# A change to a kernel

A Trainium2 kernel in raw Bass. Each change is traced through the code before it is run; then its result is given, and at the end why.

## The inputs

From the reference program:

~~~python
kernel_name = 'mk_recurrent_d1_jaxref_r8_f9bd36'
~~~

The reference program's inputs, by name, type and shape:

~~~text
L0_attn_x: float32 [1, 2048, 128]
L0_attn_w_qkv: float32 [3072, 128]
L0_attn_w_fproj: float32 [64, 32]
L0_attn_b_fproj: float32 [64]
L0_attn_w_out: float32 [128, 1024]
L0_attn_b_out: float32 [128]
L0_ffn_router_w: float32 [128, 64]
L0_ffn_router_b: float32 [64]
L0_ffn_w1: float32 [64, 128, 32]
L0_ffn_b1: float32 [64, 32]
L0_ffn_w2: float32 [64, 32, 128]
L0_ffn_b2: float32 [64, 128]
L0_ffn_sw1: float32 [2, 128, 256]
L0_ffn_sb1: float32 [2, 256]
L0_ffn_sw2: float32 [2, 256, 128]
L0_ffn_sb2: float32 [2, 128]
~~~

## The kernel

This version passes the check below. Parts that the changes do not touch are left out, as marked.

~~~python
from contextlib import ExitStack
import numpy as np
import concourse.bass as bass
from concourse import mybir
F32 = mybir.dt.float32
F32R = mybir.dt.float32r
F16 = mybir.dt.float16
U32 = mybir.dt.uint32
ALU = mybir.AluOpType
ACT = mybir.ActivationFunctionType
AX = mybir.AxisListType
RMAX = bass.bass_isa.ReduceOp.absmax
P = 128
N = 2048
D = 128
NT = N // P
H = 16
DH = 64
PAIRS = H // 2
QC = 512
NQ = N // QC
QT = QC // P
STEPS = N // (2 * P)
UNITS = 2 * NQ
PAIR_STEPS = UNITS * STEPS
PF = 4
KC = N // 512
LEAD = 3
WCOLS = 5 * DH
E = 64
TOPK = 8
HID = 2560
NB = HID // P
NBR = 2048 // P
EPS = 1e-5
SCALE = DH ** -0.5
VW = 2 * DH + 2
OW = 2 * DH + 1
DMA = 16
MOVES = 18
MAX_AT = 2
PROJ_AT = (0, 3, 7, 9)
ROT_AT = (1, 5, 8, 11)
V_AT = (15, 23)
SPLIT_AT = 24
def dve_low(L):
    return 512 if 2 <= L % (NQ * STEPS) < 17 else 384
# ... lines 48 to 69 left out
PRE = head_items() + max_items(0) + [("turn_max", 0)] + max_items(1)[:2 * (STEPS - MAX_AT)]
A1 = len(PRE) + sum(len(items(0, s, False)) for s in range(STEPS))
AP = sum(len(items(U, s, False)) for U in range(1, UNITS + 1) for s in range(STEPS))
def program(nc, x, w_head, wqkv_all, wf, bf, four, cos, sin, w_out, b_out, rw, rb, w1, b1, w2, b2, sb2,
            expand, eye, out):
    ctx = ExitStack()
    with ctx:
        def sb(name, shape, dt, where=ctx):
            return where.enter_context(nc.sbuf_tensor(name, shape, dt))
        def sem(name):
            return ctx.enter_context(nc.semaphore(name))
        gate = sb("gate", [P, NT, D], F32)
        xh16 = sb("xh16", [P, N], F16)
        xl16 = sb("xl16", [P, N], F16)
        cos_sb = sb("cos_sb", [P, N], F32)
        sin_sb = sb("sin_sb", [P, N], F32)
        fenc = sb("fenc", [P, N], F32)
        eye_sb = sb("eye_sb", [P, P], F32)
        bout_sb = sb("bout_sb", [P, D], F32)
        wmax = sb("wmax", [P, 4], F32)
        early = ExitStack()
        x_sb = sb("x_sb", [P, NT, D], F32, early)
        xn = sb("xn", [P, NT, D], F32, early)
        x_hi = sb("x_hi", [P, N], F32R, early)
        x_lo = sb("x_lo", [P, N], F32R, early)
        stats = sb("stats", [P, NT, 6], F32, early)
        mv = sb("mv", [P, NT, 2], F32, early)
        rs = sb("rs", [P, 4, NT], F32, early)
        wqkv_sb = sb("wqkv_sb", [P, 3 * H * DH], F32, early)
        four_sb = sb("four_sb", [32, N], F32, early)
        wf_sb = sb("wf_sb", [32, P], F32, early)
        bf_sb = sb("bf_sb", [P, 1], F32, early)
        rw_sb = sb("rw_sb", [P, E], F32, early)
        rw_hi = sb("rw_hi", [P, E], F32R, early)
        rw_lo = sb("rw_lo", [P, E], F32R, early)
        rb_sb = sb("rb_sb", [P, E], F32, early)
        logit = sb("logit", [P, NT, E], F32, early)
# ... lines 107 to 110 left out
        cwt = sb("cwt", [P, NT, 2, E], F32, early)
        cw = sb("cw", [P, N], F32R, early)
        ex_in = sb("ex_in", [P, NBR, P], F32, early)
        ex = sb("ex", [P, NBR, P], F32R, early)
        w1_sb = sb("w1_sb", [P, HID], F32, early)
        w1_hi = sb("w1_hi", [P, HID], F32R, early)
        w1_lo = sb("w1_lo", [P, HID], F32R, early)
        b1_sb = sb("b1_sb", [P, NB], F32, early)
        w2_sb = sb("w2_sb", [P, NB, D], F32, early)
        b2_sb = sb("b2_sb", [P, D], F32, early)
        b2_hi = sb("b2_hi", [P, D], F32R, early)
        b2_lo = sb("b2_lo", [P, D], F32R, early)
        sb2_sb = sb("sb2_sb", [P, 2], F32, early)
        sb2_sum = sb("sb2_sum", [P, 1], F32, early)
        act_h = sb("act_h", [P, 2, 512], F32, early)
        hid = sb("hid", [P, 2, 512], F32, early)
        gate_t = sb("gate_t", [P, 512], F32, early)
        early.close()
# ... lines 129 to 153 left out
        ps_s = ctx.enter_context(nc.psum_tensor("ps_s", [P, 2, 2, 512], F32))
        ps_a = ctx.enter_context(nc.psum_tensor("ps_a", [P, 2, 512], F32))
        ps_o = ctx.enter_context(nc.psum_tensor("ps_o", [P, 2, 512], F32))
        ld_again = sem("ld_again")
        ld_x, ld_mlp, ld_pos = sem("ld_x"), sem("ld_mlp"), sem("ld_pos")
        dve_seq = sem("dve_seq")
        var_ready, std_ready = sem("var_ready"), sem("std_ready")
        xn_ready, xt_ready, x_split = sem("xn_ready"), sem("xt_ready"), sem("x_split")
        fenc_ready = sem("fenc_ready")
        wmax_ready, wvall_ready = sem("wmax_ready"), sem("wvall_ready")
        logit_ready, shifted, exps = sem("logit_ready"), sem("shifted"), sem("exps")
        cw_tok, cw_turned, cw_ready = sem("cw_tok"), sem("cw_turned"), sem("cw_ready")
        h_ready, c_ready, sil_ready = sem("h_ready"), sem("c_ready"), sem("sil_ready")
        hid_ready, y_done = sem("hid_ready"), sem("y_done")
        gate_sil, gate_turned, gate_done = sem("gate_sil"), sem("gate_turned"), sem("gate_done")
        w_loaded, w_high, w_split = sem("w_loaded"), sem("w_high"), sem("w_split")
# ... lines 170 to 179 left out
        MLP_LOADS = 13
# ... lines 181 to 184 left out
        def _(sp):
            sp.dma_start(x_sb[:], x[0].rearrange("(t p) d -> p t d", p=P)).then_inc(ld_x, DMA)
            sp.dma_start(eye_sb[:], eye).then_inc(ld_x, DMA)
            for dst, src in ((rw_sb, rw), (rb_sb, rb), (wf_sb, wf), (bf_sb, bf), (four_sb, four),
                             (wqkv_sb, wqkv_all), (w1_sb, w1), (b1_sb, b1), (ex_in, expand), (w2_sb, w2),
                             (b2_sb, b2), (sb2_sb, sb2), (bout_sb, b_out)):
                sp.dma_start(dst[:], src).then_inc(ld_mlp, DMA)
            sp.dma_start(cos_sb[:], cos).then_inc(ld_pos, DMA)
            sp.dma_start(sin_sb[:], sin).then_inc(ld_pos, DMA)
            sp.wait_ge(gate_done, 4)
            sp.dma_start(w_in[:], w_head[0]).then_inc(w_loaded, DMA)
            def move(first, end, a, chunks):
                sp.wait_ge(lo_done, chunks + end)
                c = slice(first * 512, end * 512)
                for dst, src, p0 in ((qm1[a][0:DH, c], qk_hi, 0), (qm1[a][DH:P, c], qk_lo, 0),
                                     (km1[a][0:DH, c], qk_hi, DH), (km1[a][DH:P, c], qk_hi, DH),
                                     (qm2[a][0:DH, c], qk_hi, 0), (km2[a][0:DH, c], qk_lo, DH)):
                    sp.dma_start(dst.bitcast(F32), src[p0:p0 + DH, c].bitcast(F32)).then_inc(moved, DMA)
            def max_row(U, consumed):
                a, qc = (U // NQ) % 2, U % NQ
                sp.wait_ge(aux_free, consumed)
                for part in range(2):
                    sp.dma_start(qm2[a][DH + part:DH + part + 1, qc * QC:(qc + 1) * QC].bitcast(F32)
# ... lines 208 to 244 left out
            sp.wait_ge(pl_dve, PAIRS * PAIR_STEPS)
            sp.wait_ge(pl_pool, PAIRS * PAIR_STEPS)
            sp.dma_start(x_again, x[0].rearrange("(t p) d -> p t d", p=P)).then_inc(ld_again, DMA)
            for c in range(NQ):
                sp.wait_ge(fin, c + 1)
                sp.dma_start(out_v[:, QT * c:QT * c + QT, :], o_sb[:, QT * c:QT * c + QT, :]).then_inc(stored, DMA)
            sp.wait_ge(stored, NQ * DMA)
        @block.tensor
        def _(pe):
            mm = nc.tensor.matmul
            def mm3(dst, s_hi, s_lo, m_hi, m_lo, start=True, stop=True):
                mm(dst, s_hi, m_hi, start=start, stop=False)
                mm(dst, s_lo, m_hi, start=False, stop=False)
                return mm(dst, s_hi, m_lo, start=False, stop=stop)
            pe.wait_ge(ld_x, 2 * DMA)
            for c in range(4):
                pe.wait_ge(xn_ready, c + 1)
                for i in range(4):
                    last = nc.tensor.transpose(ps_s[:, c // 2, c % 2, i * P:(i + 1) * P], xn[:, 4 * c + i, :], eye_sb[:])
                last.then_inc(xt_ready, 1)
            pe.wait_ge(x_split, 4)
            pe.wait_ge(ld_mlp, MLP_LOADS * DMA)
            for c in range(4):
                mm(ps_s[:, c // 2, c % 2, :], wf_sb[:], four_sb[:, c * 512:(c + 1) * 512], start=True, stop=True)\
                    .then_inc(fenc_ready, 1)
            pe.wait_ge(dve_seq, 1)
            for i in range(NT):
                dst = ps_o[:, i // 8, (i % 8) * E:(i % 8 + 1) * E]
# ... lines 273 to 276 left out
            pe.wait_ge(cw_tok, 1)
            for c in range(4):
                if c >= 2:
                    pe.wait_ge(cw_ready, c - 1)
                for i in range(4):
                    last = nc.tensor.transpose(ps_a[:, c % 2, i * P:(i + 1) * P], cwt[:, 4 * c + i, :, :], eye_sb[:])
                last.then_inc(cw_turned, 1)
            pe.wait_ge(cw_ready, 4)
            with pe.Fori(0, 4) as tc:
                tok = bass.ts(tc, 512)
                def down(j):
                    if j < NBR:
                        pe.wait_ge(hid_ready, tc * NBR + (j + 1))
                    else:
                        pe.wait_ge(sil_ready, tc * NB + (j + 1))
                    mm(ps_o[:, 0, :], w2_sb[:, j, :], hid[:, j % 2, :], start=False, stop=(j == NB - 1))\
                        .then_inc(y_done, 1)
                mm(ps_o[:, 0, :], b2_hi[:], cw[:, tok], start=True, stop=False)
                mm(ps_o[:, 0, :], b2_lo[:], cw[:, tok], start=False, stop=False)
                for j in range(NB):
                    if j >= 2:
                        pe.wait_ge(sil_ready, tc * NB + (j - 1))
                    c = slice(j * P, (j + 1) * P)
                    mm3(ps_s[:, j % 2, 0, :], w1_hi[:, c], w1_lo[:, c], x_hi[:, tok], x_lo[:, tok]).then_inc(h_ready, 1)
                    if j < NBR:
                        mm(ps_s[:, j % 2, 1, :], ex[:, j, :], cw[:, tok], start=True, stop=True).then_inc(c_ready, 1)
                    if j >= 1:
                        down(j - 1)
                down(NB - 1)
                pe.wait_ge(gate_sil, tc + 1)
                for i in range(4):
                    last = nc.tensor.transpose(ps_a[:, 0, i * P:(i + 1) * P], gate_t[:, i * P:(i + 1) * P], eye_sb[:])
                last.then_inc(gate_turned, 1)
            pe.wait_ge(gate_done, 4)
            def aux(it, k, g, hn, wo_count, turned):
                kind, bank = it[0], k % 2
                dst = ps_a[:, bank, :]
                if k >= 2:
                    pe.wait_ge(aux_free, k - 1 + AP * g)
                if kind == "max":
                    _, U, qt, kc = it
                    a, qc = (U // NQ) % 2, U % NQ
                    if qc == 0 and qt == 0 and kc == 0:
                        pe.wait_ge(moved, DMA * MOVES * (U // NQ + 1) + 2 * DMA * MOVES * g)
                    q0 = qc * QC + qt * P
                    last = mm(dst, qm1[a][:, q0:q0 + P], km1[a][:, kc * 512:(kc + 1) * 512], start=True, stop=True)
                elif kind == "turn_max":
                    U = it[1]
                    pe.wait_ge(max_ready, U + 1 + UNITS * g)
                    last = mm(ps_a[0:QT, bank, 0:P], max_n[:, U % 2, :], eye_sb[:], start=True, stop=True)
                elif kind in ("proj", "rot"):
                    if it == ("proj", 0):
                        pe.wait_ge(w_split, hn + 1)
                    w = slice(0, P) if kind == "proj" else slice(P, 2 * P)
                    t = slice(it[1] * 512, (it[1] + 1) * 512)
                    last = mm3(dst, w_hi[:, w], w_lo[:, w], xh16[:, t], xl16[:, t])
                elif kind == "v":
                    for i in range(8):
                        t = slice((8 * it[1] + i) * P, (8 * it[1] + i + 1) * P)
                        last = mm3(dst[:, i * DH:(i + 1) * DH], xh16[:, t], xl16[:, t], w_hi[:, 2 * P:], w_lo[:, 2 * P:])
                elif kind == "turn_o":
                    pe.wait_ge(o_ready, NQ + it[1] + 1 + UNITS * g)
                    for i in range(QT):
                        last = nc.tensor.transpose(dst[:, i * P:(i + 1) * P], o_sb[:, QT * it[1] + i, :], eye_sb[:])
                else:
                    pe.wait_ge(aux_free, turned + AP * g)
                    pe.wait_ge(wo_loaded, wo_count)
                    for i in range(QT):
                        last = mm(dst[:, i * P:(i + 1) * P], ot_sb[:, i * P:(i + 1) * P], wo_sb[:], start=True, stop=True)
                last.then_inc(aux_ready, 1)
            def scores(L, i, g):
                U = L // STEPS
# ... lines 349 to 361 left out
            def times_v(L, n, g):
                U = L // STEPS
# ... lines 364 to 385 left out
            def unit(U, g, k, last):
                turned = 0
                for s in range(STEPS):
                    L = U * STEPS + s
# ... lines 390 to 421 left out
        def _(act):
            act.wait_ge(var_ready, 1)
            nc.scalar.activation(rs[:, 1, :], rs[:, 0, :], ACT.Sqrt).then_inc(std_ready, 1)
            act.wait_ge(shifted, 1)
            nc.scalar.activation(prob[:], logit[:], ACT.Exp).then_inc(exps, 1)
            act.wait_ge(cw_ready, 4)
            with act.Fori(0, 4) as tc:
                for j in range(NB):
                    act.wait_ge(h_ready, tc * NB + (j + 1))
                    if j < NBR:
                        if j >= 2:
                            act.wait_ge(hid_ready, tc * NBR + (j - 1))
                        dst = act_h[:, j % 2, :]
                    else:
                        act.wait_ge(y_done, tc * NB + (j - 1))
                        dst = hid[:, j % 2, :]
                    nc.scalar.activation(dst, ps_s[:, j % 2, 0, :], ACT.Silu, bias=b1_sb[:, j:j + 1]).then_inc(sil_ready, 1)
                act.wait_ge(y_done, tc * NB + NB)
                nc.scalar.activation(gate_t[:], ps_o[:, 0, :], ACT.Silu, bias=sb2_sum[:, 0:1]).then_inc(gate_sil, 1)
            act.wait_ge(gate_done, 4)
            def exp_step(L, g):
                act.wait_ge(s_ready, L + 1 + PAIR_STEPS * g)
                if L >= PF:
                    act.wait_ge(pl_dve, L - PF + 1 + PAIR_STEPS * g)
                    act.wait_ge(pl_pool, L - PF + 1 + PAIR_STEPS * g)
                if L >= 4:
                    act.wait_ge(pv_done, L - 3 + PAIR_STEPS * g)
                nc.scalar.activation(pf[:, L % PF, :].rearrange("p (i q) -> p i q", i=2), ps_s[:, L % 2, :, :],
                                     ACT.Exp, scale=SCALE)
                nc.scalar.activation(ph[:, L % 4, :].rearrange("p (i q) -> p i q", i=2), ps_s[:, L % 2, :, :],
                                     ACT.Exp, scale=SCALE).then_inc(probs_ready, 1)
            def high_part(c, hn, first):
                if c == 0 and not first:
                    act.wait_ge(moved, DMA * MOVES * hn)
# ... lines 456 to 462 left out
            def unit(U, g, last):
                for s in range(STEPS):
                    L = U * STEPS + s
# ... lines 466 to 484 left out
        def _(dve):
            V = nc.vector
            seq = [0]
            def link(ins):
                seq[0] += 1
                ins.then_inc(dve_seq, 1)
                dve.wait_ge(dve_seq, seq[0])
            dve.wait_ge(ld_mlp, MLP_LOADS * DMA)
            V.tensor_copy(rw_hi[:], rw_sb[:]).then_inc(w_high, 1)
            dve.wait_ge(w_high, 1)
            link(V.tensor_tensor(rw_lo[:], rw_sb[:], rw_hi[:].bitcast(F32), ALU.subtract))
            dve.wait_ge(ld_x, 2 * DMA)
            for i in range(NT):
                st = V.bn_stats(stats[:, i, :], x_sb[:, i, :])
# ... lines 499 to 501 left out
            link(st)
            V.tensor_scalar(rs[:, 0, :], mv[:, :, 1], EPS, None, ALU.add).then_inc(var_ready, 1)
            dve.wait_ge(std_ready, 1)
            link(V.reciprocal(rs[:, 2, :], rs[:, 1, :]))
# ... lines 506 to 509 left out
            for i in range(NT):
                ins = V.tensor_scalar(xn[:, i, :], x_sb[:, i, :], mv[:, i, 0:1], rs[:, 1, i:i + 1], ALU.subtract, ALU.mult)
                if i % 4 == 3:
                    ins.then_inc(xn_ready, 1)
            for c in range(4):
                dve.wait_ge(xt_ready, c + 1)
                t = slice(c * 512, (c + 1) * 512)
                link(V.tensor_copy(x_hi[:, t], ps_s[:, c // 2, c % 2, :]))
                V.tensor_tensor(x_lo[:, t], ps_s[:, c // 2, c % 2, :], x_hi[:, t].bitcast(F32), ALU.subtract)
                link(V.tensor_copy(xh16[:, t], ps_s[:, c // 2, c % 2, :]))
                V.tensor_tensor(xl16[:, t], ps_s[:, c // 2, c % 2, :], xh16[:, t], ALU.subtract).then_inc(x_split, 1)
            link(V.tensor_copy(w1_hi[:], w1_sb[:]))
            V.tensor_tensor(w1_lo[:], w1_sb[:], w1_hi[:].bitcast(F32), ALU.subtract)
            V.tensor_copy(ex[:], ex_in[:])
            link(V.tensor_copy(b2_hi[:], b2_sb[:]))
            V.tensor_tensor(b2_lo[:], b2_sb[:], b2_hi[:].bitcast(F32), ALU.subtract)
            V.tensor_tensor(sb2_sum[:], sb2_sb[:, 0:1], sb2_sb[:, 1:2], ALU.add)
            for c in range(4):
                dve.wait_ge(fenc_ready, c + 1)
                V.tensor_scalar(fenc[:, c * 512:(c + 1) * 512], ps_s[:, c // 2, c % 2, :], bf_sb[:, 0:1], None, ALU.add)
            V.tensor_reduce(wmax[:, 0:1], wqkv_sb[:], AX.X, ALU.max, apply_absolute_value=True).then_inc(wmax_ready, 1)
            dve.wait_ge(logit_ready, 1)
            for b in range(2):
                ins = V.tensor_tensor(logit[:, 8 * b:8 * b + 8, :], ps_o[:, b, :].rearrange("p (t e) -> p t e", t=8),
# ... lines 534 to 551 left out
            for i in range(2):
                ins = V.tensor_tensor(cwt[:, :, i, :], logit[:], rstat[:, 4, :].unsqueeze(2).to_broadcast([P, NT, E]), ALU.mult)
            ins.then_inc(cw_tok, 1)
            for c in range(4):
                dve.wait_ge(cw_turned, c + 1)
                t = slice(c * 512, (c + 1) * 512)
                link(V.tensor_copy(cw[:, t], ps_a[:, c % 2, :]))
                V.tensor_tensor(cw[E:, t], ps_a[E:, c % 2, :], cw[E:, t].bitcast(F32), ALU.subtract).then_inc(cw_ready, 1)
            with dve.Fori(0, 4) as tc:
                for j in range(NBR):
                    dve.wait_ge(sil_ready, tc * NB + (j + 1))
                    dve.wait_ge(c_ready, tc * NBR + (j + 1))
                    if j >= 2:
                        dve.wait_ge(y_done, tc * NB + (j - 1))
                    V.tensor_tensor(hid[:, j % 2, :], ps_s[:, j % 2, 1, :], act_h[:, j % 2, :], ALU.mult)\
                        .then_inc(hid_ready, 1)
                dve.wait_ge(gate_turned, tc + 1)
                V.tensor_copy(gate[:, bass.ts(tc, 4), :], ps_a[:, 0, :].rearrange("p (t d) -> p t d", t=4))\
                    .then_inc(gate_done, 1)
            dve.wait_ge(gate_done, 4)
            dve.wait_ge(ld_pos, 2 * DMA)
            dve.wait_ge(wvall_ready, 1)
# ... lines 574 to 577 left out
            def split_weights(hn):
                dve.wait_ge(w_loaded, DMA * (hn + 1))
                V.tensor_scalar(w_hi[:], w_in[:], wmax[:, 3:4], None, ALU.mult).then_inc(w_high, 1)
                dve.wait_ge(w_high, hn + 2)
                V.scalar_tensor_tensor(out=w_lo[:], in0=w_in[:], scalar=wmax[:, 3:4], in1=w_hi[:],
                                       op0=ALU.mult, op1=ALU.subtract).then_inc(w_split, 1)
            def combine_max(U, g, k):
                dve.wait_ge(aux_free, k)
                V.tensor_reduce(max_n[:, U % 2, :], max_p[:, U % 2, :, :], AX.X, ALU.max, negate=True).then_inc(max_ready, 1)
            def low_probs(L, g):
                dve.wait_ge(probs_ready, L + 1 + PAIR_STEPS * g)
                c = slice(0, dve_low(L))
                V.tensor_tensor(pl[:, L % 4, c], pf[:, L % PF, c], ph[:, L % 4, c], ALU.subtract).then_inc(pl_dve, 1)
            def aux(it, k, g, hn, first, vpar):
                kind = it[0]
# ... lines 593 to 597 left out
                elif kind == "turn_max":
                    U = it[1]
# ... lines 600 to 631 left out
            def unit(U, g, k, last):
                hd = U // NQ
                hn = hd + 1 + 2 * g
                for s in range(STEPS):
                    L = U * STEPS + s
# ... lines 637 to 671 left out
            for it in (("turn_o", NQ - 1), ("out_proj", NQ - 1)):
                aux(it, k, PAIRS - 1, 0, False, 0)
                k += 1
            dve.wait_ge(ld_again, DMA)
            dve.wait_ge(aux_free, k + AP * (PAIRS - 1))
            for c in range(NQ):
# ... lines 678 to 681 left out
                link(V.tensor_tensor(s_acc[:, t, :], s_acc[:, t, :], gate[:, t, :], ALU.mult))
                V.tensor_tensor(o_sb[:, t, :], s_acc[:, t, :], x_again[:, t, :], ALU.add).then_inc(fin, 1)
        @block.gpsimd
        def _(pool):
            G = nc.gpsimd
            pool.wait_ge(wmax_ready, 1)
            G.partition_all_reduce(wmax[:, 1:2], wmax[:, 0:1], P, RMAX).then_inc(wvall_ready, 1)
            pool.wait_ge(wvall_ready, 1)
            pool.wait_ge(gate_done, 4)
            for a in range(2):
                G.memset(km2[a][DH:DH + 2, :].bitcast(F32), 1.0).then_inc(const_ready, 1)
                pool.wait_ge(const_ready, 2 * a + 1)
                G.memset(v_sb[a][:, :, DH:DH + 1], 1.0).then_inc(const_ready, 1)
                pool.wait_ge(const_ready, 2 * a + 2)
            def rope_add(c, hn, k):
                pool.wait_ge(aux_free, k)
                G.tensor_tensor(turn2[:, c % 2, :], turn2[:, c % 2, :], fenc[:, c * 512:(c + 1) * 512], ALU.add).then_inc(rope_a, 1)
                pool.wait_ge(rope_a, 4 * hn + c + 1)
                G.tensor_tensor(turn1[:, c % 2, :], turn1[:, c % 2, :], turn2[:, c % 2, :], ALU.add).then_inc(rope_sum, 1)
            def low_part(c, hn):
                pool.wait_ge(hi_done, 4 * hn + c + 1)
                G.tensor_tensor(qk_lo[:, c * 512:(c + 1) * 512], turn1[:, c % 2, :],
                                qk_hi[:, c * 512:(c + 1) * 512].bitcast(F32), ALU.subtract).then_inc(lo_done, 1)
# ... lines 705 to 718 left out
            def unit(U, g, k, last):
# ... lines 720 to 723 left out
                for s in range(STEPS):
                    L = U * STEPS + s
# ... lines 726 to 759 left out
def constants():
    freqs = (10000.0 ** (-np.arange(0, DH, 2, dtype=np.float64) / DH)).astype(np.float32)
    pos = np.arange(N, dtype=np.float32)[:, None]
    ang = (pos * freqs).astype(np.float64)
    cos = np.repeat(np.cos(ang), 2, axis=1).T.astype(np.float32)
    sin = np.repeat(np.sin(ang), 2, axis=1).T.astype(np.float32)
    sin[:DH // 2] *= -1
    ff = (pos * np.arange(1, 17, dtype=np.float32)).astype(np.float64)
    four = np.concatenate([np.sin(ff), np.cos(ff)], axis=1).T.astype(np.float32)
    expand = np.zeros((P, NBR, P), np.float32)
    for j in range(NBR):
        for c in range(P):
            expand[4 * j + c // 32, j, c] = expand[E + 4 * j + c // 32, j, c] = 1
    return {"cos": np.concatenate([cos, cos]), "sin": np.concatenate([sin, sin]), "four": four,
            "expand": expand, "eye": np.eye(P, dtype=np.float32)}
def kernel(**inputs):
# ... lines 776 to 783 left out
    w1 = _np.concatenate([i["ffn_w1"].transpose(1, 0, 2).reshape(D, -1), i["ffn_sw1"].transpose(1, 0, 2).reshape(D, -1)], axis=1)
    b1 = _np.concatenate([i["ffn_b1"].reshape(-1), i["ffn_sb1"].reshape(-1)]).reshape(NB, P).T
    w2 = _np.concatenate([i["ffn_w2"].reshape(-1, D), i["ffn_sw2"].reshape(-1, D)]).reshape(NB, P, D).transpose(1, 0, 2)
    wf = i["attn_w_fproj"].T
    bf = i["attn_b_fproj"][:, None]
    c = constants()
    arrays = {
# ... lines 791 to 793 left out
        "b_out": _np.tile(i["attn_b_out"], (P, 1)), "rw": i["ffn_router_w"],
        "rb": _np.tile(i["ffn_router_b"], (P, 1)), "w1": w1, "b1": b1, "w2": w2,
# ... lines 796 to 799 left out
    args = [nc.dram_tensor(k, v.shape, _mybir.dt.from_np(v.dtype), kind="ExternalInput").ap() for k, v in arrays.items()]
    args.append(nc.dram_tensor("out", (1, N, D), _mybir.dt.float32, kind="ExternalOutput").ap())
# ... lines 802 to 805 left out
~~~

## The check

Each version is built for the chip and then run in the instruction-level simulator with its race detector on. The run must end, and the outputs must be finite and agree with the reference within bounds. A version can fail by a data race, a semaphore race, a deadlock, NaN or inf, wrong values, a read of memory that it has not written, or a refusal by the build. The simulator fills memory that was never written with NaN and refuses most reads of bytes that still belong to an earlier tile. The race detector takes semaphore waits and drains, with what follows from them, as order. Queue order serves between TensorE's matmuls and transposes, except in the row-tile case below; on another engine it does not order a compute instruction's write after an earlier compute instruction's read, whatever the distance. It also counts as data races, when nothing orders them, two engines on one PSUM bank and 32-partition quadrant, reads included; two matmuls from different row tiles of one tiling mode into one bank and quadrant; and two Pool instructions in which different Q7 cores both read or both write the same 16 partitions, the cores being counted from each operand's start partition. A wait on an engine's compute instruction covers its earlier compute instructions. Most reads of SBUF or PSUM bytes last written under another tensor's name are refused, padding included.

## Change 1, to the kernel above

~~~diff
--- before.py
+++ after.py
@@ -32,6 +32,9 @@
 HID = 2560
 NB = HID // P
 NBR = 2048 // P
+NBS = NB - NBR
+SHARED = NQ * NBS
+DOWN = 3
 EPS = 1e-5
 SCALE = DH ** -0.5
 VW = 2 * DH + 2
@@ -88,15 +91,11 @@
         bout_sb = sb("bout_sb", [P, D], F32)
         wmax = sb("wmax", [P, 4], F32)
         early = ExitStack()
-        x_sb = sb("x_sb", [P, NT, D], F32, early)
-        xn = sb("xn", [P, NT, D], F32, early)
         x_hi = sb("x_hi", [P, N], F32R, early)
         x_lo = sb("x_lo", [P, N], F32R, early)
         stats = sb("stats", [P, NT, 6], F32, early)
         mv = sb("mv", [P, NT, 2], F32, early)
         rs = sb("rs", [P, 4, NT], F32, early)
-        wqkv_sb = sb("wqkv_sb", [P, 3 * H * DH], F32, early)
-        four_sb = sb("four_sb", [32, N], F32, early)
         wf_sb = sb("wf_sb", [32, P], F32, early)
         bf_sb = sb("bf_sb", [P, 1], F32, early)
         rw_sb = sb("rw_sb", [P, E], F32, early)
@@ -108,23 +107,32 @@
         rest = sb("rest", [P, NT, E], F32, early)
         top = sb("top", [P, NT, TOPK], F32, early)
         rstat = sb("rstat", [P, 5, NT], F32, early)
-        cwt = sb("cwt", [P, NT, 2, E], F32, early)
         cw = sb("cw", [P, N], F32R, early)
-        ex_in = sb("ex_in", [P, NBR, P], F32, early)
         ex = sb("ex", [P, NBR, P], F32R, early)
-        w1_sb = sb("w1_sb", [P, HID], F32, early)
         w1_hi = sb("w1_hi", [P, HID], F32R, early)
         w1_lo = sb("w1_lo", [P, HID], F32R, early)
         b1_sb = sb("b1_sb", [P, NB], F32, early)
-        w2_sb = sb("w2_sb", [P, NB, D], F32, early)
+        w2_hi = sb("w2_hi", [P, HID], F32R, early)
+        w2_lo = sb("w2_lo", [P, HID], F32R, early)
         b2_sb = sb("b2_sb", [P, D], F32, early)
         b2_hi = sb("b2_hi", [P, D], F32R, early)
         b2_lo = sb("b2_lo", [P, D], F32R, early)
         sb2_sb = sb("sb2_sb", [P, 2], F32, early)
         sb2_sum = sb("sb2_sum", [P, 1], F32, early)
-        act_h = sb("act_h", [P, 2, 512], F32, early)
-        hid = sb("hid", [P, 2, 512], F32, early)
+        with ExitStack() as over:
+            ex_in = sb("ex_in", [P, NBR, P], F32, over)
+        hid = sb("hid", [P, 4, 512], F32, early)
         gate_t = sb("gate_t", [P, 512], F32, early)
+        with ExitStack() as over:
+            four_sb = sb("four_sb", [32, N], F32, over)
+        cwt = sb("cwt", [P, NT, 2, E], F32, early)
+        with ExitStack() as over:
+            xn = sb("xn", [P, NT, D], F32, over)
+            w1_sb = sb("w1_sb", [P, HID], F32, over)
+            w2_sb = sb("w2_sb", [P, HID], F32, over)
+        hid_hi = sb("hid_hi", [P, 4, 512], F32R, early)
+        hid_lo = sb("hid_lo", [P, 4, 512], F32R, early)
+        wqkv_sb = sb("wqkv_sb", [P, 3 * H * DH], F32, early)
         early.close()
         qm1 = [sb(f"qm1_{a}", [P, N], F32R) for a in range(2)]
         km1 = [sb(f"km1_{a}", [P, N], F32R) for a in range(2)]
@@ -152,19 +160,28 @@
         ot_sb = sb("ot_sb", [P, QC], F32)
         s_acc = sb("s_acc", [P, NT, D], F32)
         ps_s = ctx.enter_context(nc.psum_tensor("ps_s", [P, 2, 2, 512], F32))
+        with ExitStack() as over:
+            ps_y = over.enter_context(nc.psum_tensor("ps_y", [P, N], F32))
         ps_a = ctx.enter_context(nc.psum_tensor("ps_a", [P, 2, 512], F32))
         ps_o = ctx.enter_context(nc.psum_tensor("ps_o", [P, 2, 512], F32))
         ld_again = sem("ld_again")
-        ld_x, ld_mlp, ld_pos = sem("ld_x"), sem("ld_mlp"), sem("ld_pos")
+        ld_x = [sem(f"ld_x{c}") for c in range(4)]
+        ld_eye, ld_small, ld_w1, ld_w2, ld_ex = sem("ld_eye"), sem("ld_small"), sem("ld_w1"), sem("ld_w2"), sem("ld_ex")
+        ld_pos, ld_wqkv = sem("ld_pos"), sem("ld_wqkv")
         dve_seq = sem("dve_seq")
         var_ready, std_ready = sem("var_ready"), sem("std_ready")
-        xn_ready, xt_ready, x_split = sem("xn_ready"), sem("xt_ready"), sem("x_split")
-        fenc_ready = sem("fenc_ready")
+        xn_ready, xt_ready = sem("xn_ready"), sem("xt_ready")
+        x_high, x_split = sem("x_high"), sem("x_split")
+        rw_high, rw_split, b2_high, b2_split = sem("rw_high"), sem("rw_split"), sem("b2_high"), sem("b2_split")
+        mlp_high, mlp_split = sem("mlp_high"), sem("mlp_split")
+        ex_ready = sem("ex_ready")
+        fenc_ready, fenc_done = sem("fenc_ready"), sem("fenc_done")
         wmax_ready, wvall_ready = sem("wmax_ready"), sem("wvall_ready")
         logit_ready, shifted, exps = sem("logit_ready"), sem("shifted"), sem("exps")
-        cw_tok, cw_turned, cw_ready = sem("cw_tok"), sem("cw_turned"), sem("cw_ready")
+        cw_tok, cw_turned, cw_high, cw_ready = sem("cw_tok"), sem("cw_turned"), sem("cw_high"), sem("cw_ready")
         h_ready, c_ready, sil_ready = sem("h_ready"), sem("c_ready"), sem("sil_ready")
         hid_ready, y_done = sem("hid_ready"), sem("y_done")
+        high_shared, high_routed, low_ready = sem("high_shared"), sem("high_routed"), sem("low_ready")
         gate_sil, gate_turned, gate_done = sem("gate_sil"), sem("gate_turned"), sem("gate_done")
         w_loaded, w_high, w_split = sem("w_loaded"), sem("w_high"), sem("w_split")
         wo_loaded = sem("wo_loaded")
@@ -177,20 +194,26 @@
         pv_done, acc_copied = sem("pv_done"), sem("acc_copied")
         rec_ready, osum_ready, o_ready = sem("rec_ready"), sem("osum_ready"), sem("o_ready")
         const_ready, fin, stored = sem("const_ready"), sem("fin"), sem("stored")
-        MLP_LOADS = 13
+        SMALL = 8
         x_again = pf[:, 0:2, :].rearrange("p a (t d) -> p (a t) d", d=D)
         out_v = out[0].rearrange("(t p) d -> p t d", p=P)
         block = ctx.enter_context(nc.Block())
         @block.sync
         def _(sp):
-            sp.dma_start(x_sb[:], x[0].rearrange("(t p) d -> p t d", p=P)).then_inc(ld_x, DMA)
-            sp.dma_start(eye_sb[:], eye).then_inc(ld_x, DMA)
-            for dst, src in ((rw_sb, rw), (rb_sb, rb), (wf_sb, wf), (bf_sb, bf), (four_sb, four),
-                             (wqkv_sb, wqkv_all), (w1_sb, w1), (b1_sb, b1), (ex_in, expand), (w2_sb, w2),
-                             (b2_sb, b2), (sb2_sb, sb2), (bout_sb, b_out)):
-                sp.dma_start(dst[:], src).then_inc(ld_mlp, DMA)
-            sp.dma_start(cos_sb[:], cos).then_inc(ld_pos, DMA)
-            sp.dma_start(sin_sb[:], sin).then_inc(ld_pos, DMA)
+            x_v = x[0].rearrange("(t p) d -> p t d", p=P)
+            for c in range(4):
+                sp.dma_start(gate[:, 4 * c:4 * c + 4, :], x_v[:, 4 * c:4 * c + 4, :]).then_inc(ld_x[c], DMA)
+            sp.dma_start(eye_sb[:], eye).then_inc(ld_eye, DMA)
+            for dst, src in ((rw_sb, rw), (rb_sb, rb), (wf_sb, wf), (bf_sb, bf), (four_sb, four), (b1_sb, b1),
+                             (b2_sb, b2), (sb2_sb, sb2)):
+                sp.dma_start(dst[:], src).then_inc(ld_small, DMA)
+            sp.dma_start(w1_sb[:], w1).then_inc(ld_w1, DMA)
+            sp.dma_start(w2_sb[:], w2).then_inc(ld_w2, DMA)
+            sp.dma_start(ex_in[:], expand).then_inc(ld_ex, DMA)
+            for dst, src in ((cos_sb, cos), (sin_sb, sin), (bout_sb, b_out)):
+                sp.dma_start(dst[:], src).then_inc(ld_pos, DMA)
+            sp.wait_ge(mlp_split, 2)
+            sp.dma_start(wqkv_sb[:], wqkv_all).then_inc(ld_wqkv, DMA)
             sp.wait_ge(gate_done, 4)
             sp.dma_start(w_in[:], w_head[0]).then_inc(w_loaded, DMA)
             def move(first, end, a, chunks):
@@ -256,57 +279,95 @@
                 mm(dst, s_hi, m_hi, start=start, stop=False)
                 mm(dst, s_lo, m_hi, start=False, stop=False)
                 return mm(dst, s_hi, m_lo, start=False, stop=stop)
-            pe.wait_ge(ld_x, 2 * DMA)
+            pe.wait_ge(ld_eye, DMA)
             for c in range(4):
                 pe.wait_ge(xn_ready, c + 1)
                 for i in range(4):
-                    last = nc.tensor.transpose(ps_s[:, c // 2, c % 2, i * P:(i + 1) * P], xn[:, 4 * c + i, :], eye_sb[:])
+                    last = nc.tensor.transpose(ps_y[:, c * 512 + i * P:c * 512 + (i + 1) * P], xn[:, 4 * c + i, :], eye_sb[:])
                 last.then_inc(xt_ready, 1)
-            pe.wait_ge(x_split, 4)
-            pe.wait_ge(ld_mlp, MLP_LOADS * DMA)
-            for c in range(4):
-                mm(ps_s[:, c // 2, c % 2, :], wf_sb[:], four_sb[:, c * 512:(c + 1) * 512], start=True, stop=True)\
-                    .then_inc(fenc_ready, 1)
-            pe.wait_ge(dve_seq, 1)
+            pe.wait_ge(rw_split, 1)
             for i in range(NT):
-                dst = ps_o[:, i // 8, (i % 8) * E:(i % 8 + 1) * E]
+                if i % 4 == 0:
+                    pe.wait_ge(x_split, i // 4 + 1)
+                dst = ps_s[:, i // 8, 1, (i % 8) * E:(i % 8 + 1) * E]
                 t = slice(i * P, (i + 1) * P)
                 mm3(dst, x_hi[:, t], x_lo[:, t], rw_hi[:], rw_lo[:], stop=False)
                 last = mm(dst, x_lo[:, t], rw_lo[:], start=False, stop=True)
             last.then_inc(logit_ready, 1)
+            pe.wait_ge(ld_small, SMALL * DMA)
+            for c in range(4):
+                mm(ps_y[:, c * 512:(c + 1) * 512], wf_sb[:], four_sb[:, c * 512:(c + 1) * 512], start=True, stop=True)\
+                    .then_inc(fenc_ready, 1)
+            def up(tc, j, n):
+                if not (isinstance(n, int) and n < 2):
+                    pe.wait_ge(sil_ready, n - 1)
+                c = slice(j * P, (j + 1) * P)
+                tok = bass.ts(tc, 512)
+                mm3(ps_s[:, j % 2, 0, :], w1_hi[:, c], w1_lo[:, c], x_hi[:, tok], x_lo[:, tok]).then_inc(h_ready, 1)
+                if j < NBR:
+                    if not (isinstance(n, int) and n < SHARED + 2):
+                        pe.wait_ge(hid_ready, n - (SHARED + 1))
+                    mm(ps_s[:, j % 2, 1, :], ex[:, j, :], cw[:, tok], start=True, stop=True).then_inc(c_ready, 1)
+            def down(tc, j, n):
+                if isinstance(n, int) and n < SHARED and n % NBS == 0:
+                    pe.wait_ge(fenc_done, n // NBS + 1)
+                pe.wait_ge(low_ready, n + 1)
+                c = slice(j * P, (j + 1) * P)
+                mm3(ps_y[:, bass.ts(tc, 512)], w2_hi[:, c], w2_lo[:, c], hid_hi[:, j % 4, :], hid_lo[:, j % 4, :],
+                    start=(j == NBR), stop=(j == NBR - 1)).then_inc(y_done, 1)
+            def down_b2(tc):
+                mm(ps_y[:, bass.ts(tc, 512)], b2_hi[:], cw[:, bass.ts(tc, 512)], start=False, stop=False)
+                mm(ps_y[:, bass.ts(tc, 512)], b2_lo[:], cw[:, bass.ts(tc, 512)], start=False, stop=False)
+            def turn_gate(tc):
+                pe.wait_ge(gate_sil, tc + 1)
+                for i in range(4):
+                    last = nc.tensor.transpose(ps_y[:, bass.ds(tc * 512 + i * P, P)], gate_t[:, i * P:(i + 1) * P], eye_sb[:])
+                last.then_inc(gate_turned, 1)
+            pe.wait_ge(mlp_split, 2)
+            pe.wait_ge(fenc_done, 4)
+            for i in range(NBS):
+                up(0, NBR + i, i)
+                if i >= DOWN:
+                    down(0, NBR + i - DOWN, i - DOWN)
+            with pe.Fori(0, NQ - 1) as t:
+                for i in range(NBS):
+                    up(t + 1, NBR + i, t * NBS + (NBS + i))
+                    if i < DOWN:
+                        down(t, NB - DOWN + i, t * NBS + (NBS + i - DOWN))
+                    else:
+                        down(t + 1, NBR + i - DOWN, t * NBS + (NBS + i - DOWN))
             pe.wait_ge(cw_tok, 1)
             for c in range(4):
                 if c >= 2:
                     pe.wait_ge(cw_ready, c - 1)
                 for i in range(4):
-                    last = nc.tensor.transpose(ps_a[:, c % 2, i * P:(i + 1) * P], cwt[:, 4 * c + i, :, :], eye_sb[:])
+                    last = nc.tensor.transpose(ps_s[:, c % 2, 1, i * P:(i + 1) * P], cwt[:, 4 * c + i, :, :], eye_sb[:])
                 last.then_inc(cw_turned, 1)
             pe.wait_ge(cw_ready, 4)
-            with pe.Fori(0, 4) as tc:
-                tok = bass.ts(tc, 512)
-                def down(j):
-                    if j < NBR:
-                        pe.wait_ge(hid_ready, tc * NBR + (j + 1))
+            pe.wait_ge(ex_ready, 1)
+            pe.wait_ge(b2_split, 1)
+            for j in range(NBR):
+                up(0, j, SHARED + j)
+                if j < DOWN:
+                    down(NQ - 1, NB - DOWN + j, SHARED - DOWN + j)
+                else:
+                    if j == DOWN:
+                        down_b2(0)
+                    down(0, j - DOWN, SHARED + j - DOWN)
+            with pe.Fori(0, NQ - 1) as t:
+                for j in range(NBR):
+                    up(t + 1, j, t * NBR + (SHARED + NBR + j))
+                    if j < DOWN:
+                        down(t, NBR - DOWN + j, t * NBR + (SHARED + NBR + j - DOWN))
                     else:
-                        pe.wait_ge(sil_ready, tc * NB + (j + 1))
-                    mm(ps_o[:, 0, :], w2_sb[:, j, :], hid[:, j % 2, :], start=False, stop=(j == NB - 1))\
-                        .then_inc(y_done, 1)
-                mm(ps_o[:, 0, :], b2_hi[:], cw[:, tok], start=True, stop=False)
-                mm(ps_o[:, 0, :], b2_lo[:], cw[:, tok], start=False, stop=False)
-                for j in range(NB):
-                    if j >= 2:
-                        pe.wait_ge(sil_ready, tc * NB + (j - 1))
-                    c = slice(j * P, (j + 1) * P)
-                    mm3(ps_s[:, j % 2, 0, :], w1_hi[:, c], w1_lo[:, c], x_hi[:, tok], x_lo[:, tok]).then_inc(h_ready, 1)
-                    if j < NBR:
-                        mm(ps_s[:, j % 2, 1, :], ex[:, j, :], cw[:, tok], start=True, stop=True).then_inc(c_ready, 1)
-                    if j >= 1:
-                        down(j - 1)
-                down(NB - 1)
-                pe.wait_ge(gate_sil, tc + 1)
-                for i in range(4):
-                    last = nc.tensor.transpose(ps_a[:, 0, i * P:(i + 1) * P], gate_t[:, i * P:(i + 1) * P], eye_sb[:])
-                last.then_inc(gate_turned, 1)
+                        if j == DOWN:
+                            down_b2(t + 1)
+                        down(t + 1, j - DOWN, t * NBR + (SHARED + NBR + j - DOWN))
+                    if j == 6:
+                        turn_gate(t)
+            for j in range(NBR - DOWN, NBR):
+                down(NQ - 1, j, SHARED + (NQ - 1) * NBR + j)
+            turn_gate(NQ - 1)
             pe.wait_ge(gate_done, 4)
             def aux(it, k, g, hn, wo_count, turned):
                 kind, bank = it[0], k % 2
@@ -422,22 +483,55 @@
         def _(act):
             act.wait_ge(var_ready, 1)
             nc.scalar.activation(rs[:, 1, :], rs[:, 0, :], ACT.Sqrt).then_inc(std_ready, 1)
+            act.wait_ge(ld_w1, DMA)
+            nc.scalar.activation(w1_hi[:], w1_sb[:], ACT.Copy).then_inc(mlp_high, 1)
+            act.wait_ge(ld_w2, DMA)
+            nc.scalar.activation(w2_hi[:], w2_sb[:], ACT.Copy).then_inc(mlp_high, 1)
+            for c in range(4):
+                act.wait_ge(xt_ready, c + 1)
+                t = slice(c * 512, (c + 1) * 512)
+                nc.scalar.activation(x_hi[:, t], ps_y[:, t], ACT.Copy).then_inc(x_high, 1)
+                nc.scalar.activation(xh16[:, t], ps_y[:, t], ACT.Copy).then_inc(x_high, 1)
+            act.wait_ge(ld_small, SMALL * DMA)
+            for c in range(4):
+                act.wait_ge(fenc_ready, c + 1)
+                nc.scalar.activation(fenc[:, c * 512:(c + 1) * 512], ps_y[:, c * 512:(c + 1) * 512], ACT.Identity,
+                                     bias=bf_sb[:, 0:1]).then_inc(fenc_done, 1)
             act.wait_ge(shifted, 1)
             nc.scalar.activation(prob[:], logit[:], ACT.Exp).then_inc(exps, 1)
-            act.wait_ge(cw_ready, 4)
-            with act.Fori(0, 4) as tc:
-                for j in range(NB):
-                    act.wait_ge(h_ready, tc * NB + (j + 1))
-                    if j < NBR:
-                        if j >= 2:
-                            act.wait_ge(hid_ready, tc * NBR + (j - 1))
-                        dst = act_h[:, j % 2, :]
-                    else:
-                        act.wait_ge(y_done, tc * NB + (j - 1))
-                        dst = hid[:, j % 2, :]
-                    nc.scalar.activation(dst, ps_s[:, j % 2, 0, :], ACT.Silu, bias=b1_sb[:, j:j + 1]).then_inc(sil_ready, 1)
-                act.wait_ge(y_done, tc * NB + NB)
-                nc.scalar.activation(gate_t[:], ps_o[:, 0, :], ACT.Silu, bias=sb2_sum[:, 0:1]).then_inc(gate_sil, 1)
+            def silu(j, n):
+                act.wait_ge(h_ready, n + 1)
+                if not (isinstance(n, int) and n < 4):
+                    act.wait_ge(low_ready, n - 3)
+                nc.scalar.activation(hid[:, j % 4, :], ps_s[:, j % 2, 0, :], ACT.Silu, bias=b1_sb[:, j:j + 1])\
+                    .then_inc(sil_ready, 1)
+            def high_hidden(j, n):
+                act.wait_ge(sil_ready, n + 1)
+                if not (isinstance(n, int) and n < 4):
+                    act.wait_ge(y_done, n - 3)
+                nc.scalar.activation(hid_hi[:, j % 4, :], hid[:, j % 4, :], ACT.Copy).then_inc(high_shared, 1)
+            def silu_gate(tc):
+                act.wait_ge(y_done, tc * NBR + (SHARED + NBR))
+                if not (isinstance(tc, int) and tc == 0):
+                    act.wait_ge(gate_turned, tc)
+                nc.scalar.activation(gate_t[:], ps_y[:, bass.ts(tc, 512)], ACT.Silu, bias=sb2_sum[:, 0:1]).then_inc(gate_sil, 1)
+            act.wait_ge(ex_ready, 1)
+            for i in range(NBS):
+                silu(NBR + i, i)
+                high_hidden(NBR + i, i)
+            with act.Fori(0, NQ - 1) as t:
+                for i in range(NBS):
+                    silu(NBR + i, t * NBS + (NBS + i))
+                    high_hidden(NBR + i, t * NBS + (NBS + i))
+            act.wait_ge(b2_split, 1)
+            for j in range(NBR):
+                silu(j, SHARED + j)
+            with act.Fori(0, NQ - 1) as t:
+                for j in range(NBR):
+                    silu(j, t * NBR + (SHARED + NBR + j))
+                    if j == 4:
+                        silu_gate(t)
+            silu_gate(NQ - 1)
             act.wait_ge(gate_done, 4)
             def exp_step(L, g):
                 act.wait_ge(s_ready, L + 1 + PAIR_STEPS * g)
@@ -489,13 +583,10 @@
                 seq[0] += 1
                 ins.then_inc(dve_seq, 1)
                 dve.wait_ge(dve_seq, seq[0])
-            dve.wait_ge(ld_mlp, MLP_LOADS * DMA)
-            V.tensor_copy(rw_hi[:], rw_sb[:]).then_inc(w_high, 1)
-            dve.wait_ge(w_high, 1)
-            link(V.tensor_tensor(rw_lo[:], rw_sb[:], rw_hi[:].bitcast(F32), ALU.subtract))
-            dve.wait_ge(ld_x, 2 * DMA)
             for i in range(NT):
-                st = V.bn_stats(stats[:, i, :], x_sb[:, i, :])
+                if i % 4 == 0:
+                    dve.wait_ge(ld_x[i // 4], DMA)
+                st = V.bn_stats(stats[:, i, :], gate[:, i, :])
             link(st)
             for i in range(NT):
                 st = V.bn_aggr(mv[:, i, :], stats[:, i, :])
@@ -508,29 +599,28 @@
             link(V.tensor_scalar(rs[:, 3, :], rs[:, 1, :], -0.5, 1.5, ALU.mult, ALU.add))
             link(V.tensor_tensor(rs[:, 1, :], rs[:, 3, :], rs[:, 2, :], ALU.mult))
             for i in range(NT):
-                ins = V.tensor_scalar(xn[:, i, :], x_sb[:, i, :], mv[:, i, 0:1], rs[:, 1, i:i + 1], ALU.subtract, ALU.mult)
+                ins = V.tensor_scalar(xn[:, i, :], gate[:, i, :], mv[:, i, 0:1], rs[:, 1, i:i + 1], ALU.subtract, ALU.mult)
                 if i % 4 == 3:
                     ins.then_inc(xn_ready, 1)
+            dve.wait_ge(ld_small, SMALL * DMA)
+            V.tensor_copy(rw_hi[:], rw_sb[:]).then_inc(rw_high, 1)
+            V.tensor_copy(b2_hi[:], b2_sb[:]).then_inc(b2_high, 1)
+            V.tensor_tensor(sb2_sum[:], sb2_sb[:, 0:1], sb2_sb[:, 1:2], ALU.add)
+            dve.wait_ge(rw_high, 1)
+            V.tensor_tensor(rw_lo[:], rw_sb[:], rw_hi[:].bitcast(F32), ALU.subtract).then_inc(rw_split, 1)
+            dve.wait_ge(b2_high, 1)
+            V.tensor_tensor(b2_lo[:], b2_sb[:], b2_hi[:].bitcast(F32), ALU.subtract).then_inc(b2_split, 1)
             for c in range(4):
-                dve.wait_ge(xt_ready, c + 1)
                 t = slice(c * 512, (c + 1) * 512)
-                link(V.tensor_copy(x_hi[:, t], ps_s[:, c // 2, c % 2, :]))
-                V.tensor_tensor(x_lo[:, t], ps_s[:, c // 2, c % 2, :], x_hi[:, t].bitcast(F32), ALU.subtract)
-                link(V.tensor_copy(xh16[:, t], ps_s[:, c // 2, c % 2, :]))
-                V.tensor_tensor(xl16[:, t], ps_s[:, c // 2, c % 2, :], xh16[:, t], ALU.subtract).then_inc(x_split, 1)
-            link(V.tensor_copy(w1_hi[:], w1_sb[:]))
-            V.tensor_tensor(w1_lo[:], w1_sb[:], w1_hi[:].bitcast(F32), ALU.subtract)
-            V.tensor_copy(ex[:], ex_in[:])
-            link(V.tensor_copy(b2_hi[:], b2_sb[:]))
-            V.tensor_tensor(b2_lo[:], b2_sb[:], b2_hi[:].bitcast(F32), ALU.subtract)
-            V.tensor_tensor(sb2_sum[:], sb2_sb[:, 0:1], sb2_sb[:, 1:2], ALU.add)
-            for c in range(4):
-                dve.wait_ge(fenc_ready, c + 1)
-                V.tensor_scalar(fenc[:, c * 512:(c + 1) * 512], ps_s[:, c // 2, c % 2, :], bf_sb[:, 0:1], None, ALU.add)
-            V.tensor_reduce(wmax[:, 0:1], wqkv_sb[:], AX.X, ALU.max, apply_absolute_value=True).then_inc(wmax_ready, 1)
+                dve.wait_ge(x_high, 2 * c + 1)
+                V.tensor_tensor(x_lo[:, t], ps_y[:, t], x_hi[:, t].bitcast(F32), ALU.subtract)
+                dve.wait_ge(x_high, 2 * c + 2)
+                V.tensor_tensor(xl16[:, t], ps_y[:, t], xh16[:, t], ALU.subtract).then_inc(x_split, 1)
+            dve.wait_ge(ld_ex, DMA)
+            V.tensor_copy(ex[:], ex_in[:]).then_inc(ex_ready, 1)
             dve.wait_ge(logit_ready, 1)
             for b in range(2):
-                ins = V.tensor_tensor(logit[:, 8 * b:8 * b + 8, :], ps_o[:, b, :].rearrange("p (t e) -> p t e", t=8),
+                ins = V.tensor_tensor(logit[:, 8 * b:8 * b + 8, :], ps_s[:, b, 1, :].rearrange("p (t e) -> p t e", t=8),
                                       rb_sb[:].unsqueeze(1).to_broadcast([P, 8, E]), ALU.add)
             link(ins)
             link(V.tensor_reduce(rstat[:, 0, :], logit[:], AX.X, ALU.max))
@@ -549,27 +639,40 @@
             V.tensor_tensor(logit[:], prob[:], rest[:], ALU.subtract)
             link(V.tensor_reduce(rstat[:, 3, :], top[:], AX.X, ALU.add))
             link(V.reciprocal(rstat[:, 4, :], rstat[:, 3, :]))
+            dve.wait_ge(fenc_done, 4)
             for i in range(2):
                 ins = V.tensor_tensor(cwt[:, :, i, :], logit[:], rstat[:, 4, :].unsqueeze(2).to_broadcast([P, NT, E]), ALU.mult)
             ins.then_inc(cw_tok, 1)
             for c in range(4):
                 dve.wait_ge(cw_turned, c + 1)
                 t = slice(c * 512, (c + 1) * 512)
-                link(V.tensor_copy(cw[:, t], ps_a[:, c % 2, :]))
-                V.tensor_tensor(cw[E:, t], ps_a[E:, c % 2, :], cw[E:, t].bitcast(F32), ALU.subtract).then_inc(cw_ready, 1)
-            with dve.Fori(0, 4) as tc:
+                V.tensor_copy(cw[:, t], ps_s[:, c % 2, 1, :]).then_inc(cw_high, 1)
+                dve.wait_ge(cw_high, c + 1)
+                V.tensor_tensor(cw[E:, t], ps_s[E:, c % 2, 1, :], cw[E:, t].bitcast(F32), ALU.subtract).then_inc(cw_ready, 1)
+            dve.wait_ge(ld_wqkv, DMA)
+            V.tensor_reduce(wmax[:, 0:1], wqkv_sb[:], AX.X, ALU.max, apply_absolute_value=True).then_inc(wmax_ready, 1)
+            def weigh(j, n):
+                m = n - SHARED
+                dve.wait_ge(sil_ready, n + 1)
+                dve.wait_ge(c_ready, m + 1)
+                V.tensor_tensor(hid[:, j % 4, :], ps_s[:, j % 2, 1, :], hid[:, j % 4, :], ALU.mult).then_inc(hid_ready, 1)
+                dve.wait_ge(hid_ready, m + 1)
+                dve.wait_ge(y_done, n - 3)
+                V.tensor_copy(hid_hi[:, j % 4, :], hid[:, j % 4, :]).then_inc(high_routed, 1)
+            def keep_gate(tc):
+                dve.wait_ge(gate_turned, tc + 1)
+                V.tensor_copy(gate[:, bass.ts(tc, 4), :], ps_y[:, bass.ts(tc, 512)].rearrange("p (t d) -> p t d", t=4))\
+                    .then_inc(gate_done, 1)
+            for j in range(NBR):
+                weigh(j, SHARED + j)
+            with dve.Fori(0, NQ - 1) as t:
                 for j in range(NBR):
-                    dve.wait_ge(sil_ready, tc * NB + (j + 1))
-                    dve.wait_ge(c_ready, tc * NBR + (j + 1))
-                    if j >= 2:
-                        dve.wait_ge(y_done, tc * NB + (j - 1))
-                    V.tensor_tensor(hid[:, j % 2, :], ps_s[:, j % 2, 1, :], act_h[:, j % 2, :], ALU.mult)\
-                        .then_inc(hid_ready, 1)
-                dve.wait_ge(gate_turned, tc + 1)
-                V.tensor_copy(gate[:, bass.ts(tc, 4), :], ps_a[:, 0, :].rearrange("p (t d) -> p t d", t=4))\
-                    .then_inc(gate_done, 1)
+                    weigh(j, t * NBR + (SHARED + NBR + j))
+                    if j == 7:
+                        keep_gate(t)
+            keep_gate(NQ - 1)
             dve.wait_ge(gate_done, 4)
-            dve.wait_ge(ld_pos, 2 * DMA)
+            dve.wait_ge(ld_pos, 3 * DMA)
             dve.wait_ge(wvall_ready, 1)
             link(V.tensor_scalar(wmax[:, 2:3], wmax[:, 1:2], 2.0 ** -100, None, ALU.max))
             link(V.tensor_single_scalar(wmax[:, 2:3].bitcast(U32), wmax[:, 2:3].bitcast(U32), 0x7F800000, ALU.bitwise_and))
@@ -684,9 +787,24 @@
         @block.gpsimd
         def _(pool):
             G = nc.gpsimd
+            for i, (lo, w, hi) in enumerate(((w1_lo, w1_sb, w1_hi), (w2_lo, w2_sb, w2_hi))):
+                pool.wait_ge(mlp_high, i + 1)
+                G.tensor_tensor(lo[:], w[:], hi[:].bitcast(F32), ALU.subtract).then_inc(mlp_split, 1)
+            def low_hidden(j):
+                G.tensor_tensor(hid_lo[:, j % 4, :], hid[:, j % 4, :], hid_hi[:, j % 4, :].bitcast(F32), ALU.subtract)\
+                    .then_inc(low_ready, 1)
+            pool.wait_ge(mlp_split, 2)
+            with pool.Fori(0, NQ) as t:
+                for i in range(NBS):
+                    pool.wait_ge(high_shared, t * NBS + (i + 1))
+                    low_hidden(i)
             pool.wait_ge(wmax_ready, 1)
             G.partition_all_reduce(wmax[:, 1:2], wmax[:, 0:1], P, RMAX).then_inc(wvall_ready, 1)
             pool.wait_ge(wvall_ready, 1)
+            with pool.Fori(0, NQ) as t:
+                for j in range(NBR):
+                    pool.wait_ge(high_routed, t * NBR + (j + 1))
+                    low_hidden(j)
             pool.wait_ge(gate_done, 4)
             for a in range(2):
                 G.memset(km2[a][DH:DH + 2, :].bitcast(F32), 1.0).then_inc(const_ready, 1)
@@ -783,7 +901,7 @@
     w_head = _np.concatenate([w[0], w[1], w[0][:, swap], w[1][:, swap], w[2]], axis=1).transpose(0, 2, 1)
     w1 = _np.concatenate([i["ffn_w1"].transpose(1, 0, 2).reshape(D, -1), i["ffn_sw1"].transpose(1, 0, 2).reshape(D, -1)], axis=1)
     b1 = _np.concatenate([i["ffn_b1"].reshape(-1), i["ffn_sb1"].reshape(-1)]).reshape(NB, P).T
-    w2 = _np.concatenate([i["ffn_w2"].reshape(-1, D), i["ffn_sw2"].reshape(-1, D)]).reshape(NB, P, D).transpose(1, 0, 2)
+    w2 = _np.concatenate([i["ffn_w2"].reshape(-1, D), i["ffn_sw2"].reshape(-1, D)]).reshape(NB, P, D).transpose(1, 0, 2).reshape(P, HID)
     wf = i["attn_w_fproj"].T
     bf = i["attn_b_fproj"][:, None]
     c = constants()
~~~

### Trace

1. Hunks in order.
- Constants: `NBS`=4, `SHARED`=16, `DOWN`=3.
- SBUF: `x_sb` and `act_h` go. `w2_hi/lo` and `hid_hi/lo` come in. `ex_in`, `four_sb`, `xn`, `w1_sb` and `w2_sb` sit in short stacks that later tensors overlay. `hid` grows to 4 slots.
- PSUM: `ps_y` (4 banks) is laid over `ps_a` and `ps_o`.
- Semaphores: loads are split. `x_high`, `rw_high`, `b2_high`, `mlp_high`, `mlp_split`, `ex_ready`, `fenc_done`, `cw_high`, `high_shared`, `high_routed` and `low_ready` are added.
- Sync: x is loaded into `gate`, loads move to new semaphores, and `wqkv_sb` waits on `mlp_split`.
- PE: transposes go into `ps_y`, logits into `ps_s[:, b, 1]`, and the MLP is pipelined as `up`/`down`.
- ACT: takes the w1/w2 high parts, the `x_hi` and `xh16` copies from `ps_y`, fenc, silu and the shared high parts.
- DVE: `rw_hi` increments `rw_high` instead of `w_high`. It also does the `x_lo`/`xl16` subtracts, `weigh` and `keep_gate`.
- Pool: low parts of the weights and of the hidden values.
- Host: w2 is reshaped to (P, HID).

2. SBUF overlays, bytes per partition.
- `ex_in` is 16*128*4 = 8192 and `hid` is 4*512*4 = 8192, so they coincide. ACT waits `ex_ready` before the first `silu`, and `ex_ready` follows the only read of `ex_in`.
- `four_sb` (8192) coincides with `cwt` (8192). DVE waits `fenc_done` 4 before writing `cwt`, and fenc 4 follows the last matmul on `four_sb`.
- `xn`+`w1_sb`+`w2_sb` = 8192+10240+10240 = 28672. `hid_hi`+`hid_lo`+`wqkv_sb` = 8192+8192+12288 = 28672.
- `hid_hi` lies on `xn`: ACT has waited `xt_ready` 4.
- `hid_lo` lies on `w1_sb`: Pool waits `mlp_split` 2, and `mlp_high` covers ACT's reads.
- `wqkv_sb` is loaded after `mlp_split` 2. Every overlay has its wait.

3. Load counts. The small list is rw, rb, wf, bf, four, b1, b2, sb2 = 8, which matches `SMALL = 8`. `ld_pos` gets three loads and is waited at `3 * DMA`. x has one semaphore per chunk, so no partial count can be misread. `gate` serves as x: the `xn` reads precede `xn_ready`, and `keep_gate` runs only after `gate_turned`, which descends from those reads through PE.

4. x split, trip c=0. PE writes ps_y bank 0 and increments `xt_ready` to 1. ACT then issues
`nc.scalar.activation(x_hi[:, t], ps_y[:, t], ACT.Copy).then_inc(x_high, 1)` and
`nc.scalar.activation(xh16[:, t], ps_y[:, t], ACT.Copy).then_inc(x_high, 1)`.
DVE issues `dve.wait_ge(x_high, 2 * c + 1)`, then `V.tensor_tensor(x_lo[:, t], ps_y[:, t], ...)`.
Does anything order DVE's `x_lo` read after ACT's second read? The wait value is 1, which the first copy meets. ACT's second copy has no wait on DVE in front of it. DVE's wait for 2 comes only after `x_lo`, in front of `xl16`. So ACT's `xh16` copy and DVE's `x_lo` subtract both read ps_y columns 0..511, partitions 0..127, with no edge between them. That is two engines on one bank in all four quadrants. The Trainium skill's PSUM page includes a ScalarE read against a VectorE read in the collision error.

5. Other trips of the same loop. At c=1, DVE waits 3 while ACT's fourth copy reads bank 1 unordered. At c=3, DVE waits 7 and ACT's eighth copy reads bank 3. Could the pair be ordered in some other way? DVE increments `x_split` only after `xl16`, and ACT waits on nothing from DVE until `shifted`. No edge exists. The removed code had DVE alone reading the bank. This is a bank conflict by the check's own rule.

6. fenc and logits. PE has waited `x_split` 4 before the fenc matmuls write `ps_y`, so both readers are finished. ACT reads bank c after `fenc_ready` c+1 while PE writes other banks. `down` waits `fenc_done`, which frees the banks. Logits use `ps_s[:, 0/1, 1]` while the shared `up` uses only `ps_s[:, j%2, 0]`, so the banks are distinct. The logit reads by DVE precede `cw_tok`, and only then does PE put `cwt` transposes there.

7. Shared phase. n=0,1: `up` is free. n=2 waits `sil_ready` 1, so the bank has been read. PE n=3 also issues down 0 at `low_ready` 1. The Fori at t=0, i=0 gives up n=4 (`sil_ready` 3) and down n=1; at t=2, i=3 it gives n=15 and down 12. Three downs remain (13, 14, 15), and j=0..2 of the routed prologue take them. ACT's `silu` n=4 waits `low_ready` 1, so `hid` slot 0 is free. `high_hidden` n=4 waits `y_done` 1. The cycle closes without starvation.

8. Routed phase. `up` n=18 waits `hid_ready` 1, so bank (0,1) was read. `weigh` at n=16 waits `y_done` 13, so the `hid_hi` slot is free. `hid_lo` slot 0 follows `high_routed` 1, which itself follows that `y_done`. `silu_gate(0)` waits `y_done` 32. PE issues the down for n=31 at j=2 of the next block, before `turn_gate` at j=6, whose transposes need the gate. ACT places the gate after j=4 and DVE places `keep_gate` after j=7. `up` j=6 needs `sil_ready` for j=4, which is before the gate on ACT. No block here.

9. `w_high`. The removed line `V.tensor_copy(rw_hi[:], rw_sb[:]).then_inc(w_high, 1)` gave one increment; the new one goes to `rw_high`. `split_weights` is untouched: `w_hi` increments `w_high`, then `dve.wait_ge(w_high, hn + 2)`. The first load is `w_head[0]`, waited at `DMA * (hn + 1)`, so hn=0. The count is then 1 and the wait asks for 2. No printed line adds another increment (parts of `aux` and `unit` are left out). DVE stops, `w_split` stays 0, and PE stops at `pe.wait_ge(w_split, hn + 1)`. That is a deadlock at the start of attention.

10. Operand legality. ACT writes float32r and fp16 to SBUF, and Pool touches SBUF only. DVE's `x_lo` has one PSUM input. The `ps_y` slices stay within one 512-column bank each.

11. Weighing. Two faults stand: the unordered ACT/DVE reads of one ps_y bank (step 4), and the missing `w_high` increment (step 9). The bank conflict lies in the x split, long before the attention head where the wait hangs, and it holds on every schedule since no edge orders the two reads. The forecast is a data race reported first, with the deadlock behind it should the run get that far.

Verdict before the run: it fails with a data race (chance of passing: 2 in 100).

### Result

The version failed with a data race.

~~~text
PsumBankConflict: PSUM bank conflict (core 0): DVE READ(ps_y) and the earlier Activation READ(ps_y) both use PSUM bank 4, partitions 0-31, and nothing orders them: the earlier instruction is Activation instruction #5 and engine DVE is only synchronized with Activation instructions through #4.
Prior Instruction I-5464 : ACT Activation out=[dt.float16@xh16_set:[[2048, 128], [1, 512]]] in=[dt.float32@ps_y_set:[[2048, 128], [1, 512]], 0, 1, 0] func=ActivationFunctionType.Copy  update:S[x_high]++1
Current Instruction I-6789 : DVE TensorTensor wait:S[x_high]>=1 out=[dt.float32r@x_lo_set:[[2048, 128], [1, 512]]] in=[dt.float32@ps_y_set:[[2048, 128], [1, 512]], dt.float32@x_hi_set:[[2048, 128], [1, 512]]] op=AluOpType.subtract 
~~~

## Trying a fix

Step 4 found it: Activation #5 is the first `xh16` copy, while DVE's `x_lo` subtract has `S[x_high]>=1`, covering #4 only, on bank 4. DVE must wait for both copies. Step 9's stale `hn + 2` likely hangs next and is mended too.

~~~diff
--- before.py
+++ after.py
@@ -613,7 +613,6 @@
             for c in range(4):
                 t = slice(c * 512, (c + 1) * 512)
-                dve.wait_ge(x_high, 2 * c + 1)
+                dve.wait_ge(x_high, 2 * c + 2)
                 V.tensor_tensor(x_lo[:, t], ps_y[:, t], x_hi[:, t].bitcast(F32), ALU.subtract)
-                dve.wait_ge(x_high, 2 * c + 2)
                 V.tensor_tensor(xl16[:, t], ps_y[:, t], xh16[:, t], ALU.subtract).then_inc(x_split, 1)
             dve.wait_ge(ld_ex, DMA)
@@ -682,5 +681,5 @@
                 dve.wait_ge(w_loaded, DMA * (hn + 1))
                 V.tensor_scalar(w_hi[:], w_in[:], wmax[:, 3:4], None, ALU.mult).then_inc(w_high, 1)
-                dve.wait_ge(w_high, hn + 2)
+                dve.wait_ge(w_high, hn + 1)
                 V.scalar_tensor_tensor(out=w_lo[:], in0=w_in[:], scalar=wmax[:, 3:4], in1=w_hi[:],
                                        op0=ALU.mult, op1=ALU.subtract).then_inc(w_split, 1)
~~~

Both ACT copies of a bank end before DVE's first read of it, in all four trips, and ACT's next copies use another bank. ACT waits for nothing from DVE inside that loop, so no cycle forms. `w_high` now counts only the `w_hi` writes, one per head, which `hn + 1` matches unless a left-out line increments it. The remaining risk is a later fault in the new MLP pipeline; its printed counts and overlays agree. Chance of passing: 85 in 100.

The patched version passed the check.

The run confirms both edits together, in the simulator; the patched version was not run on a chip. The moved wait cures the fault and orders what has to be ordered. It gives up the overlap of `x_lo` with the `xh16` copy. The edit to `hn + 1` was not tested alone and the hang behind `hn + 2` was never run, so the pass supports that count without proving it.

## Why change 1 failed

The check's rule decides the case: two engines on one PSUM bank and quadrant, reads included, need an order. A wait on the copy whose result DVE consumes gives none against ACT's next read of that bank. Before the change DVE alone read the transposed x, then in `ps_s`, behind `xt_ready`.

A chip would be exposed too: the Trainium skill's PSUM page reports ScalarE and VectorE reads of one bank and quadrant at the same time as `PSUM_COLLISION`, with mostly wrong data for the colliding reads.

The trace in hindsight. Step 4 decided it: it named both reads and the wait that lets them overlap. Step 5 rightly extended it to the other trips and found no edge.

Step 9 named a second fault, resting partly on left-out lines. The patched version waits for `hn + 1` and passes, which supports the count, but the hang itself was not run. The overlays of step 2 and the waits and slots of steps 7 and 8 are unchanged in the patched version, so in the simulator they hold, the transposes of `turn_gate` included.

To carry over. When a PSUM evacuation is split between ScalarE and VectorE, check that the wait before the second engine's first access covers every access of the first engine to that bank and quadrant that is not itself ordered after the second engine's accesses, and not just the result it consumes. Here ACT's later `fenc` read of the bank needs no such cover, since it follows DVE's reads through `x_split`, PE and `fenc_ready`.
